# Reordering of the start of the finish stage: layer-norm transposes, row squares, bias split and temperature set-up across the scalar, vector and tensor engines

A Trainium2 kernel in raw Bass, reviewed for correctness before it was run.

## The reference

~~~python
import numpy as np
import jax
import jax.numpy as jnp
def _softmax(x, axis=-1):
    return jax.nn.softmax(x, axis=axis)
def _gelu(x):
    return jax.nn.gelu(x, approximate=True)
def _silu(x):
    return jax.nn.silu(x)
def _sigmoid(x):
    return jax.nn.sigmoid(x)
def _layernorm(x, axis=-1, eps=1e-05):
    m = jnp.mean(x, axis=axis, keepdims=True)
    v = jnp.var(x, axis=axis, keepdims=True)
    return (x - m) / jnp.sqrt(v + eps)
def _scatter_add(tgt, idx, src, axis=0):
    return tgt.at[idx].add(src)
def _segment_sum(src, seg, n):
    return jax.ops.segment_sum(src, seg, n)
kernel_name = 'mk_xattn_ffn_d1_seqx_r2_00abdd'
def setup_inputs(seed: int=0):
    np.random.seed(seed)
    _w = jnp.asarray
    def _rec_inputs():
        import jax
        import jax.numpy as jnp
        _rk = jax.random.key(seed)
        x = -0.0002928 + 1 * jax.random.normal(jax.random.fold_in(_rk, 1), (8, 224, 512), jnp.float32)
        _lenS = 224 - jax.random.randint(jax.random.fold_in(_rk, 7), (8,), 0, max(1, 224 // 4) + 1, jnp.int32)
        _lenS2 = 750 - jax.random.randint(jax.random.fold_in(_rk, 8), (8,), 0, max(1, 750 // 4) + 1, jnp.int32)
        _ctx_1024P = jax.random.normal(jax.random.fold_in(_rk, 11), (8, 16, 512), jnp.float32)
        _ctx_1024c = jax.random.dirichlet(jax.random.fold_in(_rk, 511), 0.3 * jnp.ones((16,), jnp.float32), (8, 750))
        _ctx_1024t = jnp.einsum('bsk,bkd->bsd', _ctx_1024c, _ctx_1024P)
        _ctx_1024t = _ctx_1024t * jax.lax.rsqrt(jnp.mean(jnp.square(_ctx_1024t)) + 1e-12) * 0.953939
        ctx_1024 = -1.39393e-06 + 0.999914 * (_ctx_1024t + 0.3 * jax.random.normal(jax.random.fold_in(_rk, 611), (8, 750, 512), jnp.float32))
        fside_1xSxS2_0 = 0.000675642 + 1.00031 * jax.random.normal(jax.random.fold_in(_rk, 12), (1, 224, 750), jnp.float32)
        _validS = jnp.arange(224)[None, :] < _lenS[:, None]
        _validS2 = jnp.arange(750)[None, :] < _lenS2[:, None]
        _causal = jnp.tril(jnp.ones((224, 224), dtype=bool))
        mask_BxS2_bk0 = jnp.logical_not(jnp.broadcast_to(_validS2[:, :], (8, 750)))
        return (x, ctx_1024, fside_1xSxS2_0, mask_BxS2_bk0)
    x, ctx_1024, fside_1xSxS2_0, mask_BxS2_bk0 = _rec_inputs()
    def _L0_xattn_setup():
        import jax, jax.numpy as jnp
        import numpy as np
        EMBED_DIM = 512
        NUM_HEADS = 16
        HEAD_DIM = EMBED_DIM // NUM_HEADS
        SCALING = float(HEAD_DIM * 1.0) ** (-0.5)
        NEG_INF = float(np.finfo(np.float32).min)
        key = jax.random.key(seed)
        ks = jax.random.split(key, 8)
        B, T, S, E = (2, 1024, 1024, EMBED_DIM)
        return {'query': jax.random.normal(ks[0], (B, T, E), jnp.float32), 'key': jax.random.normal(ks[1], (B, S, E), jnp.float32), 'value': jax.random.normal(ks[2], (B, S, E), jnp.float32), 'attn_bias': jax.random.normal(ks[3], (1, T, S), jnp.float32), 'key_padding_mask': jax.random.randint(ks[4], (B, S), 0, 2).astype(bool), 'in_proj_w': jax.random.normal(ks[5], (3 * E, E), jnp.float32) * E ** (-0.5), 'in_proj_b': jnp.zeros((3 * E,), jnp.float32), 'out_proj_w': jax.random.normal(ks[6], (E, E), jnp.float32) * E ** (-0.5), 'out_proj_b': jnp.zeros((E,), jnp.float32)}
    _L0_xattn_all = _L0_xattn_setup()
    _L0_xattn_in = {k: v for k, v in _L0_xattn_all.items() if k in ('in_proj_w', 'in_proj_b', 'out_proj_w', 'out_proj_b')}
    del _L0_xattn_all
    def _L0_ffn_setup():
        import jax, jax.numpy as jnp
        import numpy as np
        IN_DIM, OUT_DIM, N_PROTO, RANK = (512, 512, 32, 16)
        key = jax.random.key(seed)
        ks = jax.random.split(key, 5)
        x = jax.random.normal(ks[0], (2, 2048, IN_DIM), dtype=jnp.float32)
        prototypes = jax.random.normal(ks[1], (N_PROTO, IN_DIM), dtype=jnp.float32) * 0.02
        B = jax.random.normal(ks[2], (N_PROTO, RANK, IN_DIM), dtype=jnp.float32) * 0.02
        A = jax.random.normal(ks[3], (N_PROTO, OUT_DIM, RANK), dtype=jnp.float32) * 0.02
        bias = jnp.zeros((N_PROTO, OUT_DIM), dtype=jnp.float32)
        temp = jnp.asarray(1.0, dtype=jnp.float32)
        return {'x': x, 'prototypes': prototypes, 'B': B, 'A': A, 'bias': bias, 'temp': temp}
    _L0_ffn_all = _L0_ffn_setup()
    _L0_ffn_in = {k: v for k, v in _L0_ffn_all.items() if k in ('prototypes', 'B', 'A', 'bias', 'temp')}
    del _L0_ffn_all
    return {'x': x, 'ctx_1024': ctx_1024, 'fside_1xSxS2_0': fside_1xSxS2_0, 'mask_BxS2_bk0': mask_BxS2_bk0, 'L0_xattn_in_proj_w': _L0_xattn_in['in_proj_w'], 'L0_xattn_in_proj_b': _L0_xattn_in['in_proj_b'], 'L0_xattn_out_proj_w': _L0_xattn_in['out_proj_w'], 'L0_xattn_out_proj_b': _L0_xattn_in['out_proj_b'], 'L0_ffn_prototypes': _L0_ffn_in['prototypes'], 'L0_ffn_B': _L0_ffn_in['B'], 'L0_ffn_A': _L0_ffn_in['A'], 'L0_ffn_bias': _L0_ffn_in['bias'], 'L0_ffn_temp': _L0_ffn_in['temp']}
def reference(x, ctx_1024, fside_1xSxS2_0, mask_BxS2_bk0, L0_xattn_in_proj_w, L0_xattn_in_proj_b, L0_xattn_out_proj_w, L0_xattn_out_proj_b, L0_ffn_prototypes, L0_ffn_B, L0_ffn_A, L0_ffn_bias, L0_ffn_temp):
    import jax
    import jax.numpy as jnp
    def _L0_xattn_ref(query, key, value, attn_bias, key_padding_mask, in_proj_w, in_proj_b, out_proj_w, out_proj_b):
        import jax, jax.numpy as jnp
        import numpy as np
        EMBED_DIM = 512
        NUM_HEADS = 16
        HEAD_DIM = EMBED_DIM // NUM_HEADS
        SCALING = float(HEAD_DIM * 1.0) ** (-0.5)
        NEG_INF = float(np.finfo(np.float32).min)
        B, T, E = query.shape
        S = key.shape[1]
        H, D = (NUM_HEADS, HEAD_DIM)
        w_q, w_k, w_v = (in_proj_w[:E], in_proj_w[E:2 * E], in_proj_w[2 * E:])
        b_q, b_k, b_v = (in_proj_b[:E], in_proj_b[E:2 * E], in_proj_b[2 * E:])
        q = (query @ w_q.T + b_q).reshape(B, T, H, D)
        k = (key @ w_k.T + b_k).reshape(B, S, H, D)
        v = (value @ w_v.T + b_v).reshape(B, S, H, D)
        scores = jnp.einsum('bthd,bshd->bhts', q * SCALING, k)
        scores = scores + attn_bias[None]
        scores = jnp.where(key_padding_mask[:, None, None, :], NEG_INF, scores)
        attn = jax.nn.softmax(scores, axis=-1)
        out = jnp.einsum('bhts,bshd->bthd', attn, v).reshape(B, T, E)
        return out @ out_proj_w.T + out_proj_b
    def _L0_ffn_ref(x, prototypes, B, A, bias, temp):
        import jax, jax.numpy as jnp
        import numpy as np
        IN_DIM, OUT_DIM, N_PROTO, RANK = (512, 512, 32, 16)
        lead = x.shape[:-1]
        xf = x.reshape(-1, IN_DIM)
        x2 = jnp.sum(xf * xf, axis=1, keepdims=True)
        p2 = jnp.sum(prototypes * prototypes, axis=1)
        d2 = x2 + p2[None, :] - 2.0 * (xf @ prototypes.T)
        dists = jnp.sqrt(jnp.maximum(d2, 0.0))
        t = jnp.maximum(jnp.abs(temp), 0.1)
        w = jax.nn.softmax(-dists / t, axis=1)
        topw, topi = jax.lax.top_k(w, 2)
        topw = topw / jnp.sum(topw, axis=1, keepdims=True)
        out = jnp.zeros((xf.shape[0], OUT_DIM), dtype=xf.dtype)
        for tslot in range(2):
            idx = topi[:, tslot]
            wt = topw[:, tslot:tslot + 1]
            h = jnp.einsum('nri,ni->nr', B[idx], xf)
            y = jnp.einsum('nor,nr->no', A[idx], h) + bias[idx]
            out = out + wt * y
        return out.reshape(*lead, OUT_DIM)
    x = x + _L0_xattn_ref(_layernorm(x, axis=-1), ctx_1024, ctx_1024, fside_1xSxS2_0, mask_BxS2_bk0, L0_xattn_in_proj_w, L0_xattn_in_proj_b, L0_xattn_out_proj_w, L0_xattn_out_proj_b)
    x = x + _L0_ffn_ref(_layernorm(x, axis=-1), L0_ffn_prototypes, L0_ffn_B, L0_ffn_A, L0_ffn_bias, L0_ffn_temp)
    return x
_drawn_inputs = setup_inputs
def setup_inputs(seed=0):
    import zlib
    import numpy as np
    out = dict(_drawn_inputs(seed))
    spreads = {'L0_xattn_in_proj_b': (0.0, 0.1),
     'L0_xattn_out_proj_b': (0.0, 0.1),
     'L0_ffn_bias': (0.0, 0.1)}
    factors = {}
    for name, (base, spread) in spreads.items():
        noise = np.random.default_rng([zlib.crc32(name.encode()), seed]).standard_normal(out[name].shape)
        drawn = base * np.exp(spread * noise) if base else spread * noise
        out[name] = jnp.asarray(drawn.astype(out[name].dtype))
    for name, factor in factors.items():
        out[name] = (out[name] * factor).astype(out[name].dtype)
    return out
~~~

## The kernel before

This version passed the check below.

Parts that the change does not touch are left out, as marked.

~~~python
import itertools
import numpy as np
from contextlib import ExitStack
import concourse.bass as bass
from concourse import mybir
F32 = mybir.dt.float32
F32R = mybir.dt.float32r
U8 = mybir.dt.uint8
ALU = mybir.AluOpType
ACT = mybir.ActivationFunctionType
AX = mybir.AxisListType
P = 128
B, T, E = 8, 224, 512
S = 750
H, D = 16, 32
NP, RK = 32, 16
KT = E // P
HG = P // D
NG = H // HG
TC = 2
TW = T // TC
ST = 6
SW = S // ST
SH = (376, 374)
SO = (0, 376)
UG = HG * TC
UB = H * TC
SCALE = float(D) ** -0.5
EPS = 1e-5
FMAX = float(np.finfo(np.float32).max)
# ... lines 31 to 56 left out
HC = 376
HALF_AT = (0, S - HC)
K_AT = (0, 2)
PB = H
PAIRS = B * PB
BANKS = ST // 2
SLOTS = 6
CHUNKS_AT = (10, 11, 13, 14, PB, PB + 1, PB + 2, PB + 4, PB + 5, PB + 6, PB + 8, PB + 9)
EARLY = 3
OUT_PAIRS = ((4, 6, 7), (8, 10, 11), (12, 14, 15))
OUT_CUTS = (0, 1, 2, 5, 7, 8, 8)
SPLITS_AT = {2: 0, 5: 1, 9: 2, 13: 3}
BIASES_AT = {3: 0, 7: 1, 11: 2, 14: 3}
ATTENDED_AT = {1: 0, 4: 1, 8: 2, 12: 3}
BT = ST // 2
PIECES = (0.1, 0.28, 0.45, 0.6, 0.72)
SUM_SHARE = 0.25
MASKED = 2.0 ** 127
BIAS_MAX = 2.0 ** 126
KEYS, VALUES, QUERIES = "keys", "values", "queries"
KEY_TILES = [(KEYS, i) for i in range(2 * NG)]
VALUE_TILES = [(VALUES, s) for s in range(ST)]
QUERY_TILES = [(QUERIES, j) for j in range(NG // 2)]
FIRST_TILES = KEY_TILES + QUERY_TILES + VALUE_TILES
NEXT_TILES = [tile for half in range(2) for pair in itertools.zip_longest(
# ... lines 82 to 84 left out
NT = len(FIRST_TILES)
HALF_A_TILES = (2 * NG + NG // 2 + 3, 2 * NG)
STEPS = {KEYS: 3 * KT, VALUES: 3 * KT, QUERIES: 6 * KT}
WEIGHT = {KEYS: 171, VALUES: 231, QUERIES: 110}
X_AT = (3, 4)
# ... lines 90 to 112 left out
CUTS = [None] + [step_shares(b) for b in range(1, B)]
# ... lines 114 to 131 left out
class Shared:
    def __init__(self, nc, ctx):
        def sb(name, shape, dt=F32):
            return ctx.enter_context(nc.sbuf_tensor(name, shape, dt))
# ... lines 136 to 148 left out
        self.at_loaded = ctx.enter_context(nc.semaphore("at_loaded"))
        self.xr_loaded = ctx.enter_context(nc.semaphore("xr_loaded"))
        self.bo_loaded = ctx.enter_context(nc.semaphore("bo_loaded"))
        self.at_hi_ready = ctx.enter_context(nc.semaphore("at_hi_ready"))
        self.at_ready = ctx.enter_context(nc.semaphore("at_ready"))
        self.xb_ready = ctx.enter_context(nc.semaphore("xb_ready"))
        self.o_ready = ctx.enter_context(nc.semaphore("o_ready"))
        self.x1_ready = ctx.enter_context(nc.semaphore("x1_ready"))
        self.y2_ready = ctx.enter_context(nc.semaphore("y2_ready"))
        self.attn_stored = [ctx.enter_context(nc.semaphore(f"attn_stored{p}")) for p in range(2)]
# ... lines 159 to 161 left out
def split_attended(eng, sh, part, at_loaded, loads, b, passed):
# ... lines 163 to 166 left out
    eng.wait_ge(sh.at_hi_ready, b + 1)
    eng.tensor_tensor(lo[:, :, :], sh.at_in, hi[:, :, :].bitcast(F32), ALU.subtract).then_inc(sh.at_ready, 1)
def add_output_bias(eng, sh, bo_row, xr_loaded, loads):
    eng.wait_ge(xr_loaded, 16 * loads)
# ... lines 171 to 173 left out
def weave(nc, x, ctx_t, bias, bias_t, mask, w_in_t, b_in, bv, b_out, scratch, attn_t, w_dram, sh):
    with ExitStack() as ctx:
        def sb(name, shape, dt=F32):
            return ctx.enter_context(nc.sbuf_tensor(name, shape, dt))
        def sem(name):
            return ctx.enter_context(nc.semaphore(name))
        def ps(name, shape):
            return ctx.enter_context(nc.psum_tensor(name, shape, F32))
# ... lines 182 to 184 left out
        NBLK = 3
        MROW = NBLK * D
# ... lines 187 to 310 left out
        def _(eng):
# ... lines 312 to 335 left out
            def load_keys(n, half):
                b, g = divmod(n, NG)
                p = n % 2
                heads = slice(2 * half, 2 * half + 2)
                rows = slice(g * P + 2 * half * D, g * P + (2 * half + 2) * D)
                landed = kq_loaded[p][half]
                if n >= 2:
# ... lines 343 to 354 left out
                for j in range(NBLK):
                    eng.dma_start(k_st[p][j * D:(j + 1) * D, heads, :].bitcast(F32),
                                  scratch["k"][b, (0, 1, 0)[j], rows, :]
                                  .rearrange("(r d) s -> d r s", d=D)).then_inc(landed, 16)
                    eng.dma_start(q_st[p][j * D:(j + 1) * D, heads, :].bitcast(F32),
                                  scratch["q"][b, (0, 0, 1)[j], rows, :]
                                  .rearrange("(r d) t -> d r t", d=D)).then_inc(landed, 16)
            def store_attn(n):
# ... lines 363 to 437 left out
        def _(eng):
# ... lines 439 to 454 left out
            def split(b, f, k):
# ... lines 456 to 460 left out
                eng.wait_ge(ctx_hi_done[f], KT * b + k + 1)
                eng.tensor_tensor(ctx_lo[f][:, k, :], src, ctx_hi[f][:, k, :].bitcast(F32), ALU.subtract)\
                   .then_inc(ctx_ready[f], 1)
            def split_tile(b, n):
                kind, i = tiles_of(b)[n]
                parts = part_count(b, n)
                if kind == KEYS:
# ... lines 468 to 474 left out
                    eng.tensor_tensor(k_lo[r][:, 0:SH[f]], k_full[r][:, 0:SH[f]], k_hi[r][:, 0:SH[f]].bitcast(F32),
                                      ALU.subtract).then_inc(k_ready, 1)
                if kind == QUERIES:
                    r, before = query_staging(b, i)
# ... lines 479 to 483 left out
                    eng.tensor_tensor(q_lo[r][:, :, :], q_full[:, :, :], q_hi[r][:, :, :].bitcast(F32),
                                      ALU.subtract).then_inc(q_ready, 1)
            def load_weights(i):
                j, k = divmod(i, KT)
# ... lines 488 to 490 left out
            def split_weights(i):
# ... lines 492 to 495 left out
                eng.wait_ge(wf_hi_done, i + 1)
                eng.tensor_tensor(w_lo[j][:, k, :], wf_stage[i % 2], w_hi[j][:, k, :].bitcast(F32), ALU.subtract)\
                   .then_inc(wf_lo_done, 1)
            def root(b):
# ... lines 500 to 707 left out
        def _(eng):
            def low_tile(b, n):
                kind, i = tiles_of(b)[n]
                src = acc[n % 2]
                if kind == KEYS:
# ... lines 713 to 715 left out
                    nc.vector.scalar_tensor_tensor(
                        k_lo[r][:, 0:SH[f]], src[:, 0:SH[f]], bias_col[:, NG + g:NG + g + 1],
                        k_hi[r][:, 0:SH[f]].bitcast(F32), ALU.add, ALU.subtract).then_inc(k_ready, 1)
                elif kind == QUERIES:
                    r, before = query_staging(b, i)
                    eng.wait_ge(q_hi_ready, NG * b + 2 * i + 2)
                    for m in range(2):
                        g = 2 * i + m
                        last = nc.vector.scalar_tensor_tensor(
                            q_lo[r][:, m, :], src[:, m * T:(m + 1) * T], nbq[:, g:g + 1],
                            q_hi[r][:, m, :].bitcast(F32), ALU.add, ALU.subtract)
                    last.then_inc(q_ready, 1)
            def low_x(b, c, src):
                eng.wait_ge(xt_hi_ready, TC * b + c + 1)
                nc.vector.tensor_tensor(xt_lo[:, :, c * TW:(c + 1) * TW],
                                        src[:, 0:KT * TW].rearrange("p (k t) -> p k t", k=KT),
                                        xt_hi[:, :, c * TW:(c + 1) * TW].bitcast(F32), ALU.subtract)\
                    .then_inc(xt_ready, 1)
            def x_stats(b, c):
# ... lines 735 to 752 left out
            def normalise_rows():
                eng.wait_ge(newton_step, 4 * B + 4)
                eng.wait_ge(wf_lo_done, len(w_dram) * KT)
                for c in range(TC):
                    last = nc.vector.tensor_scalar(sh.y2[:, c, :], sh.x1_first[:, c, :], mv[:, c, 0:1],
                                                   nwt[:, 3, c:c + 1], ALU.subtract, ALU.mult)
                last.then_inc(sh.y2_ready, 1)
            def newton(b):
# ... lines 761 to 769 left out
            def normalise(b, c):
                eng.wait_ge(newton_step, 4 * b + 4)
                nc.vector.tensor_scalar(x_in[:, c, :], x_in[:, c, :], mv[:, c, 0:1], nwt[:, 3, c:c + 1],
                                        ALU.subtract, ALU.mult).then_inc(xn_ready, 1)
            def low_queries(k):
                eng.wait_ge(wq_hi_ready, k + 1)
                nc.vector.scalar_tensor_tensor(w_lo[0][:, k, :], w_stage[0][:, k, :], -SCALE,
                                               w_hi[0][:, k, :].bitcast(F32), ALU.mult, ALU.subtract)\
                    .then_inc(wq_ready, 1)
            def low_values(k):
                eng.wait_ge(wv_hi_ready, k + 1)
                nc.vector.tensor_tensor(w_lo[2][:, k, :], w_stage[2][:, k, :], w_hi[2][:, k, :].bitcast(F32),
                                        ALU.subtract).then_inc(wv_ready, 1)
            def negate_bias(c):
                eng.wait_ge(bias_loaded, 16)
# ... lines 785 to 806 left out
            def keep_signs():
                eng.wait_ge(masked_ps_ready, 1)
                nc.vector.tensor_scalar(neg_keep[:, :], out_ps[0:SW, 0:B], 1.0, None, ALU.subtract)\
                    .then_inc(keep_ready, 1)
            def negate_mean(b):
# ... lines 812 to 823 left out
            for k in range(KT):
                eng.wait_ge(wk_hi_ready, k + 1)
                nc.vector.tensor_tensor(w_lo[1][:, k, :], w_stage[1][:, k, :], w_hi[1][:, k, :].bitcast(F32),
                                        ALU.subtract).then_inc(wk_ready, 1)
                eng.wait_ge(ctx_hi_done[0], k + 1)
                nc.vector.tensor_tensor(ctx_lo[0][:, k, :], ctx_raw[:, k, :], ctx_hi[0][:, k, :].bitcast(F32),
                                        ALU.subtract).then_inc(ctx_ready[0], 1)
            eng.wait_ge(bias_col_loaded, 16)
            nc.vector.tensor_scalar(nbq[:, :], bias_col[:, 0:NG], -SCALE, None, ALU.mult).then_inc(nbq_ready, 1)
            eng.wait_ge(nbq_ready, 1)
            for n in range(NT):
# ... lines 835 to 845 left out
                if n < 2:
                    for k in range(2 * n, 2 * n + 2):
                        eng.wait_ge(ctx_hi_done[1], k + 1)
                        nc.vector.tensor_tensor(ctx_lo[1][:, k, :], ctx_raw_b[:, k, :],
                                                ctx_hi[1][:, k, :].bitcast(F32), ALU.subtract)\
                            .then_inc(ctx_ready[1], 1)
                if n == 2:
# ... lines 853 to 921 left out
        def _(eng):
# ... lines 923 to 925 left out
            PASSES = ((0, 0), (0, 1), (1, 0))
# ... lines 927 to 1099 left out
def finish(nc, x, attn_t, b_out, protos, protos_t, f_bias, temp, out, sh):
    with ExitStack() as ctx:
        def sb(name, shape, dt=F32):
            return ctx.enter_context(nc.sbuf_tensor(name, shape, dt))
        def sem(name):
            return ctx.enter_context(nc.semaphore(name))
        def ps(name, shape):
            return ctx.enter_context(nc.psum_tensor(name, shape, F32))
        PM = P // RK
        MT = NP // PM
# ... lines 1110 to 1115 left out
        p2 = sb("p2", [NP, 1])
        bst_raw = sb("bst_raw", [P, E])
        bst_hi = sb("bst_hi", [P, E], F32R)
        bst = sb("bst", [P, E], F32R)
        temp_col = sb("temp_col", [TW, 1])
        t_neg = sb("t_neg", [TW, 1])
# ... lines 1122 to 1130 left out
        yt_lo = sb("yt_lo", [P, KT, T], F32R)
        stats = sb("stats2", [TW, TC, 6])
        mv = sb("mv2", [TW, TC, 2])
        veps = sb("veps2", [TW, TC])
        sd = sb("sd2", [TW, TC])
        rstd = sb("rstd2", [TW, TC])
        nwt = sb("nwt2", [TW, 4, TC])
        x2 = sb("x2", [TW, TC])
        dot = sb("dot", [NP, T])
        d2 = sb("d2", [TW, TC, NP])
        dist = sb("dist", [TW, TC, NP])
        near = sb("near", [TW, TC, NP])
        top = sb("top", [TW, TC, 8])
        top_at = sb("top_at", [TW, TC, 8], mybir.dt.uint32)
        top_f = sb("top_f", [TW, TC, 2])
        gap = sb("gap", [TW, TC])
        ez = sb("ez", [TW, TC])
        ez1 = sb("ez1", [TW, TC])
        wt = sb("wt", [TW, 2, TC])
        pick = sb("pick", [TW, 2, TC, NP])
        route = sb("route", [TW, TC, NP])
        route_st = sb("route_st", [TW, TC, 4, NP], F32R)
        route_wide = sb("route_wide", [TW, TC, NP, RK])
        route_t = sb("route_t", [P, T], F32R)
        h_sb = sb("h_sb", [P, MT, T])
        gated = sb("gated", [P, MT, T])
        g_hi = sb("g_hi", [P, MT, T], F32R)
        g_lo = sb("g_lo", [P, MT, T], F32R)
        y_out = [sb(f"y_out{c}", [TW, E]) for c in range(TC)]
        big = [ps(f"big{c}", [P, 512]) for c in range(TC)]
        tr = [ps(f"tr{c}", [P, 512]) for c in range(TC)]
        dot_ps = ps("dot_ps", [P, 512])
        route_ps = ps("route_ps", [P, 512])
        h_ps = [ps(f"h_ps{j}", [P, 512]) for j in range(2)]
        pt_loaded = sem("pt_loaded")
        protos_loaded = sem("protos_loaded")
        small_loaded = sem("small_loaded")
        bst_ready = sem("bst_ready")
        small_step = sem("small_step")
        small_ready = sem("small_ready")
        pt_ready = sem("pt_ready")
        p2_ready = sem("p2_ready")
        passed = sem("passed3")
        at_more_loaded = sem("at_more_loaded")
        xr_more_loaded = sem("xr_more_loaded")
        bo_row_loaded = sem("bo_row_loaded")
        iota_ready = sem("iota_ready")
        o_ready, x1_ready, y2_ready = sh.o_ready, sh.x1_ready, sh.y2_ready
        ln_step = sem("ln_step3")
        veps_ready = sem("veps_ready3")
        sd_ready = sem("sd_ready3")
        x2_ready = sem("x2_ready")
        yt_ps_ready = sem("yt_ps_ready")
        yt_hi_ready = sem("yt_hi_ready")
        yt_ready = sem("yt_ready")
        dot_ps_ready = sem("dot_ps_ready")
        dot_ready = sem("dot_ready")
        dot_t_ready = sem("dot_t_ready")
        d2_ready = sem("d2_ready")
        dist_ready = sem("dist_ready")
        top_step = sem("top_step")
        gap_ready = sem("gap_ready")
        ez_ready = sem("ez_ready")
        route_ready = sem("route_ready")
        route_st_ready = sem("route_st_ready")
        wide_ready = sem("wide_ready")
        route_ps_ready = sem("route_ps_ready")
        route_t_ready = sem("route_t_ready")
        wide_ps_ready = sem("wide_ps_ready")
        h_ps_ready = sem("h_ps_ready")
        h_ready = sem("h_ready")
        gated_ready = sem("gated_ready")
        g_hi_ready = sem("g_hi_ready")
        g_ready = sem("g_ready")
        y_ps_ready = sem("y_ps_ready")
        y_ready = sem("y_ready")
        tail_gated = sem("tail_gated")
# ... lines 1208 to 1210 left out
        TOPS = 10
        LAST = B - 1
        block = ctx.enter_context(nc.Block())
        @block.sync
        def _(eng):
# ... lines 1216 to 1219 left out
                    eng.wait_ge(y_ready, 1 + TC * b + c + 1)
                    eng.dma_start(out[b, c * TW:(c + 1) * TW, :], y_out[c][:, :]).then_inc(y_stored[c], 16)
            eng.dma_start(pt_stage[:, :, :], protos_t.rearrange("(k p) n -> p k n", p=P)).then_inc(pt_loaded, 16)
            eng.dma_start(protos_sb[:, :], protos).then_inc(protos_loaded, 16)
            for r in range(4):
                eng.dma_start(bst_raw[r * NP:(r + 1) * NP, :], f_bias).then_inc(small_loaded, 16)
            eng.dma_start(temp_col[:, :], temp.partition_broadcast(TW)).then_inc(small_loaded, 16)
            for b in range(B):
                store(b)
            for c in range(TC):
                eng.wait_ge(y_stored[c], 1 + 16 * B)
        @block.gpsimd
        def _(eng):
            eng.iota(iota[:, :], [[1, NP]], 0, 0, allow_small_or_imprecise_dtypes=True).then_inc(iota_ready, 1)
            def load(b):
                eng.wait_ge(at_ready, b)
                eng.wait_ge(xb_ready, b)
                load_attended(eng, sh, x, attn_t, b, at_more_loaded, xr_more_loaded)
            def split(b):
                eng.wait_ge(o_ready, TC * b)
                eng.wait_ge(y2_ready, b - EARLY)
                split_attended(eng, sh, (at_hi, at_lo), at_more_loaded, b - EARLY, b, passed)
                eng.wait_ge(x1_ready, TC * b)
                add_output_bias(eng, sh, bo_row[:, :], xr_more_loaded, b - EARLY)
            eng.dma_start(bo_row[:, :], b_out.partition_broadcast(TW)).then_inc(bo_row_loaded, 16)
            for p in range(2):
                eng.wait_ge(sh.attn_stored[p], 1 + 16 * B * NG // 2)
            eng.wait_ge(bo_row_loaded, 16)
            for b in range(EARLY + 1, B):
                load(b)
                split(b)
        @block.scalar
        def _(eng):
            for started in (wide_ready, g_hi_ready, x2_ready):
                eng.sem_inc(started, 1)
            def deviation(b):
                eng.wait_ge(veps_ready, b)
                nc.scalar.activation(sd[:, :], veps[:, :], ACT.Sqrt).then_inc(sd_ready, 1)
            def norm(b):
                eng.wait_ge(y2_ready, b + 1)
                for c in range(TC):
                    eng.wait_ge(yt_ps_ready, TC * b + c + 1)
                    nc.scalar.activation(yt_hi[:, :, c * TW:(c + 1) * TW],
                                         tr[c][:, 0:KT * TW].rearrange("p (k t) -> p k t", k=KT),
                                         ACT.Copy).then_inc(yt_hi_ready, 1)
                for c in range(TC):
                    eng.wait_ge(x2_ready, 1 + TC * b + c)
                    nc.scalar.activation(squares[:, :], y2[:, c, :], ACT.Square,
                                         accum_out=x2[:, c:c + 1]).then_inc(x2_ready, 1)
            def copy_h(b, j):
                eng.wait_ge(h_ps_ready, 2 * b + j + 1)
                nc.scalar.activation(h_sb[:, 2 * j:2 * j + 2, :],
                                     h_ps[j][:, 0:2 * T].rearrange("p (m t) -> p m t", m=2),
                                     ACT.Copy).then_inc(h_ready, 1)
            def distance_root(b):
                eng.wait_ge(d2_ready, b + 1)
                nc.scalar.activation(dist[:, :, :], d2[:, :, :], ACT.Sqrt).then_inc(dist_ready, 1)
            def second_weight(b):
                eng.wait_ge(gap_ready, b + 1)
                nc.scalar.activation(ez[:, :], gap[:, :], ACT.Exp, scale=inv_t[:, 0:1]).then_inc(ez_ready, 1)
            def widen_route(b):
                eng.wait_ge(route_ready, b + 1)
                nc.scalar.activation(route_wide[:, :, :, :],
                                     route[:, :, :].unsqueeze(3).broadcast_to([TW, TC, NP, RK]),
                                     ACT.Copy).then_inc(wide_ready, 1)
            def route_turned(b):
                eng.wait_ge(route_ps_ready, 1 + b + 1)
                nc.scalar.activation(route_t[:, :], route_ps[:, 0:T], ACT.Copy).then_inc(route_t_ready, 1)
            def experts(b):
                eng.wait_ge(gated_ready, b + 1)
                nc.scalar.activation(g_hi[:, :, :], gated[:, :, :], ACT.Copy).then_inc(g_hi_ready, 1)
            norm(0)
            eng.wait_ge(pt_loaded, 16)
            nc.scalar.activation(pt_hi[:, :, :], pt_stage[:, :, :], ACT.Copy).then_inc(small_step, 1)
            eng.wait_ge(protos_loaded, 16)
            nc.scalar.activation(proto_squares[:, :], protos_sb[:, :], ACT.Square, accum_out=p2[:, :])\
                .then_inc(p2_ready, 1)
            eng.wait_ge(p2_ready, 1)
            deviation(1)
            eng.wait_ge(small_loaded, 16 * 5)
            nc.scalar.activation(bst_hi[:, :], bst_raw[:, :], ACT.Copy).then_inc(bst_ready, 1)
            distance_root(0)
            eng.wait_ge(small_ready, 1)
            second_weight(0)
            copy_h(0, 0)
            copy_h(0, 1)
            widen_route(0)
            norm(1)
            for b in range(LAST):
                projecting = b + EARLY + 2 < B
                route_turned(b)
                experts(b)
                if b + 2 < B:
                    deviation(b + 2)
                if not projecting:
                    copy_h(b + 1, 0)
                distance_root(b + 1)
                second_weight(b + 1)
                if projecting:
                    copy_h(b + 1, 0)
                copy_h(b + 1, 1)
                widen_route(b + 1)
                if b + 2 < B:
                    norm(b + 2)
            eng.wait_ge(y_ps_ready, TC * (LAST - 1) + 1)
            for c in range(TC):
                eng.wait_ge(tail_gated, c + 1)
                if c == 1:
                    eng.wait_ge(y_ps_ready, TC * LAST)
                nc.scalar.activation(g_hi[:, :, c * TW:(c + 1) * TW], gated[:, :, c * TW:(c + 1) * TW], ACT.Copy)\
                    .then_inc(tail_g_hi, 1)
            route_turned(LAST)
        @block.vector
        def _(eng):
            for started in (y_ready,):
                eng.sem_inc(started, 1)
            def small_first():
                eng.wait_ge(small_step, 1)
                nc.vector.tensor_tensor(pt_lo[:, :, :], pt_stage[:, :, :], pt_hi[:, :, :].bitcast(F32), ALU.subtract)\
                    .then_inc(pt_ready, 1)
            def small_later():
                eng.wait_ge(bst_ready, 1)
                for r in range(4):
                    rows = slice(r * NP, (r + 1) * NP)
                    if r % 2 == 0:
                        nc.vector.tensor_copy(bst[rows, :], bst_hi[rows, :].bitcast(F32))
                    else:
                        nc.vector.tensor_tensor(bst[rows, :], bst_raw[rows, :], bst_hi[rows, :].bitcast(F32),
                                                ALU.subtract)
                nc.vector.tensor_scalar(t_neg[:, :], temp_col[:, :], -1.0, 0.1, ALU.mult, ALU.max)\
                    .then_inc(small_step, 1)
                eng.wait_ge(small_step, 2)
                nc.vector.tensor_tensor(t_abs[:, :], temp_col[:, :], t_neg[:, :], ALU.max).then_inc(small_step, 1)
                eng.wait_ge(small_step, 3)
                nc.vector.reciprocal(inv_t[:, :], t_abs[:, :]).then_inc(small_ready, 1)
                eng.wait_ge(iota_ready, 1)
            def residual(b, c):
                if c == 0:
                    eng.wait_ge(xb_ready, b + 1)
                eng.wait_ge(o_ready, TC * b + c + 1)
                nc.vector.tensor_tensor(x1_of(b)[:, c, :], big[c][0:TW, :], xb[:, c, :], ALU.add)\
                    .then_inc(x1_ready, 1)
            def x1_of(b):
                return sh.x1_first[:, TC * b:TC * (b + 1), :] if b < EARLY else x1[:, b - EARLY, :, :]
            def norm(b):
                eng.wait_ge(x1_ready, TC * (b + 1))
                layer_norm_stats(nc, eng, x1_of(b), stats, mv, veps, ln_step, 9 * (b - 1), passed)\
                    .then_inc(veps_ready, 1)
            def normalise(b):
                eng.wait_ge(sd_ready, b)
                rsqrt_refined(nc, eng, sd, veps, rstd, nwt, ln_step, 9 * (b - 1) + 4)
                eng.wait_ge(x2_ready, 1 + TC * b)
                for c in range(TC):
                    last = nc.vector.tensor_scalar(y2[:, c, :], x1_of(b)[:, c, :], mv[:, c, 0:1],
                                                   nwt[:, 3, c:c + 1], ALU.subtract, ALU.mult)
                last.then_inc(y2_ready, 1)
            def yt_low(b):
                for c in range(TC):
                    eng.wait_ge(yt_hi_ready, TC * b + c + 1)
                    nc.vector.tensor_tensor(yt_lo[:, :, c * TW:(c + 1) * TW],
                                            tr[c][:, 0:KT * TW].rearrange("p (k t) -> p k t", k=KT),
                                            yt_hi[:, :, c * TW:(c + 1) * TW].bitcast(F32), ALU.subtract)\
                        .then_inc(yt_ready, 1)
            def routing_dot(b):
                eng.wait_ge(dot_ps_ready, b + 1)
                nc.vector.tensor_scalar(dot[:, :], dot_ps[0:NP, 0:T], -2.0, p2[:, 0:1], ALU.mult, ALU.add)\
                    .then_inc(dot_ready, 1)
            def routing(b):
# ... lines 1388 to 1400 left out
                eng.wait_ge(top_step, n + 3)
                nc.vector.tensor_tensor(gap[:, :], top[:, :, 1], top[:, :, 0], ALU.subtract).then_inc(gap_ready, 1)
                for c in range(TC):
                    nc.vector.max_index(top_at[:, c, :], top[:, c, :], near[:, c, :]).then_inc(top_step, 1)
                eng.wait_ge(top_step, n + 5)
                nc.vector.tensor_copy(top_f[:, :, :], top_at[:, :, 0:2]).then_inc(top_step, 1)
            def routing_weights(b):
                n = TOPS * b
                eng.wait_ge(ez_ready, b + 1)
# ... lines 1410 to 1430 left out
                nc.vector.tensor_tensor(route_st[:, :, 2:4, :], route[:, :, :].unsqueeze(2).broadcast_to(two),
                                        route_st[:, :, 0:2, :].bitcast(F32), ALU.subtract)\
                    .then_inc(route_st_ready, 1)
            def gate(b):
                eng.wait_ge(h_ready, 2 * b + 2)
                eng.wait_ge(g_hi_ready, 1 + b)
                for c in range(TC):
                    eng.wait_ge(wide_ps_ready, TC * b + c + 1)
                    last = nc.vector.tensor_tensor(gated[:, :, c * TW:(c + 1) * TW],
                                                   big[c][:, 0:MT * TW].rearrange("p (m t) -> p m t", m=MT),
                                                   h_sb[:, :, c * TW:(c + 1) * TW], ALU.mult)
                last.then_inc(gated_ready, 1)
            def gated_low(b):
                eng.wait_ge(g_hi_ready, 1 + b + 1)
                nc.vector.tensor_tensor(g_lo[:, :, :], gated[:, :, :], g_hi[:, :, :].bitcast(F32), ALU.subtract)\
                    .then_inc(g_ready, 1)
            def result(b, c):
                eng.wait_ge(y_ps_ready, TC * b + c + 1)
                eng.wait_ge(y_stored[c], 1 + 16 * b)
                nc.vector.tensor_tensor(y_out[c][:, :], h_ps[c][0:TW, :], x1_of(b)[:, c, :], ALU.add)\
                    .then_inc(y_ready, 1)
            def tail_gate(c):
                eng.wait_ge(h_ready, 2 * LAST + 2)
                eng.wait_ge(wide_ps_ready, TC * LAST + c + 1)
                nc.vector.tensor_tensor(gated[:, :, c * TW:(c + 1) * TW],
                                        big[c][:, 0:MT * TW].rearrange("p (m t) -> p m t", m=MT),
                                        h_sb[:, :, c * TW:(c + 1) * TW], ALU.mult).then_inc(tail_gated, 1)
            def tail_low(c):
                eng.wait_ge(tail_g_hi, c + 1)
                nc.vector.tensor_tensor(g_lo[:, :, c * TW:(c + 1) * TW], gated[:, :, c * TW:(c + 1) * TW],
                                        g_hi[:, :, c * TW:(c + 1) * TW].bitcast(F32), ALU.subtract)\
                    .then_inc(tail_g, 1)
            yt_low(0)
            small_first()
            norm(1)
            residual(EARLY, 0)
            residual(EARLY, 1)
            eng.wait_ge(p2_ready, 1)
            routing_dot(0)
            normalise(1)
            small_later()
            routing(0)
            residual(EARLY + 1, 0)
            residual(EARLY + 1, 1)
            routing_weights(0)
            yt_low(1)
            for b in range(LAST):
                ahead = b + EARLY + 2
                if b:
                    result(b - 1, 1)
                gate(b)
                routing_dot(b + 1)
                if b + 2 < B:
                    norm(b + 2)
                gated_low(b)
                if ahead < B:
                    residual(ahead, 0)
                routing(b + 1)
                if ahead < B:
                    residual(ahead, 1)
                if b + 2 < B:
                    normalise(b + 2)
                routing_weights(b + 1)
                result(b, 0)
                if b + 2 < B:
                    yt_low(b + 2)
            tail_gate(0)
            tail_gate(1)
            tail_low(0)
            result(LAST - 1, 1)
            tail_low(1)
            for c in range(TC):
                result(LAST, c)
        @block.tensor
        def _(eng):
            for started in (route_ps_ready,):
                eng.sem_inc(started, 1)
            def three_passes(out_ap, left, right, tiles, first=True, last=True):
                n = 0
                for k in range(tiles):
                    for a, c in ((0, 0), (0, 1), (1, 0)):
                        ins = nc.tensor.matmul(out_ap, left(a, k), right(c, k), start=(first and n == 0),
                                               stop=(last and n == 3 * tiles - 1))
                        n += 1
# ... lines 1515 to 1526 left out
            def transpose_y(b):
                eng.wait_ge(y2_ready, b + 1)
                for c in range(TC):
# ... lines 1530 to 1532 left out
                    last.then_inc(yt_ps_ready, 1)
            def distances(b):
                eng.wait_ge(yt_ready, TC * (b + 1))
                three_passes(dot_ps[0:NP, 0:T], lambda a, k: (pt_hi, pt_lo)[a][:, k, :],
# ... lines 1537 to 1559 left out
                    if b < LAST:
                        eng.wait_ge(x1_ready, TC * min(b + EARLY + 1, LAST) + c + 1)
                    else:
                        eng.wait_ge(gated_ready, LAST)
                    for m in range(MT):
                        last = nc.tensor.transpose(
                            big[c][:, m * TW:(m + 1) * TW],
                            route_wide[:, c, m * PM:(m + 1) * PM, :].rearrange("t n r -> t (n r)"),
                            ident[0:TW, 0:TW])
                    last.then_inc(wide_ps_ready, 1)
                eng.wait_ge(route_st_ready, 2 * b + 2)
                for c in range(TC):
                    last = nc.tensor.transpose(route_ps[:, c * TW:(c + 1) * TW],
                                               route_st[:, c, :, :].rearrange("t r n -> t (r n)").bitcast(F32),
                                               ident[0:TW, 0:TW])
                last.then_inc(route_ps_ready, 1)
            def up(b, c, m0=0, m1=MT):
                if m0 == 0:
                    if b < LAST:
                        eng.wait_ge(h_ready, 2 * (b + 1) + c + 1)
                        eng.wait_ge(g_ready, b + 1)
                    else:
                        eng.wait_ge(y_ready, 1 + TC * (LAST - 1) + c + 1)
                        eng.wait_ge(tail_g, c + 1)
                three_passes(h_ps[c][0:TW, :],
                             lambda a, k: (g_hi, g_lo)[a][:, m0 + k, c * TW:(c + 1) * TW],
                             lambda a, k: (w_hi, w_lo)[a][2][:, m0 + k, :], m1 - m0, first=(m0 == 0), last=False)
                if m1 == MT:
                    eng.wait_ge(route_t_ready, b + 1)
                    nc.tensor.matmul(h_ps[c][0:TW, :], route_t[:, c * TW:(c + 1) * TW], bst[:, :],
                                     start=False, stop=True).then_inc(y_ps_ready, 1)
            transpose_y(0)
            for c in range(TC):
                project_out(EARLY, c)
            eng.wait_ge(pt_ready, 1)
            distances(0)
            down(0, 0, 0)
            transpose_dot(0)
            for c in range(TC):
                project_out(EARLY + 1, c)
            down(0, 0, 1)
            down(0, 1, 0)
            down(0, 1, 1)
            transpose_y(1)
            eng.wait_ge(small_ready, 1)
            for b in range(LAST):
                ahead = b + EARLY + 2
                transpose_routes(b)
                distances(b + 1)
                if ahead < B:
                    project_out(ahead, 0)
                    transpose_dot(b + 1)
                    project_out(ahead, 1)
                    down(b + 1, 0, 0)
                else:
                    down(b + 1, 0, 0)
                    transpose_dot(b + 1)
                down(b + 1, 0, 1)
                down(b + 1, 1, 0)
                down(b + 1, 1, 1)
                up(b, 0)
                if b + 2 < B:
                    transpose_y(b + 2)
                    up(b, 1)
                else:
                    up(b, 1, 0, 2)
                    transpose_routes(LAST)
                    up(b, 1, 2, MT)
            for c in range(TC):
                up(LAST, c)
def build(nc, x, ctx_t, bias, bias_t, mask, w_in_t, b_in, bv, w_out_t, b_out, protos, protos_t, fb_t, fa_t, f_bias, temp,
          out):
    scratch = {
        "q": nc.dram_tensor("q_parts", [B, 2, E, T], F32, kind="Internal").ap(),
        "k": nc.dram_tensor("k_parts", [B, 2, E, S], F32, kind="Internal").ap(),
        "v": nc.dram_tensor("v_all", [B, NG, SW, ST, P], F32, kind="Internal").ap(),
        "zeros": nc.dram_tensor("zero_row", [1, HG, T], F32, kind="Internal").ap(),
        "mask": nc.dram_tensor("mask_rows", [B, S], F32, kind="Internal").ap(),
    }
    attn_t = nc.dram_tensor("attn_t", [B, E, T], F32, kind="Internal").ap()
    with ExitStack() as ctx:
        sh = Shared(nc, ctx)
        weave(nc, x, ctx_t, bias, bias_t, mask, w_in_t, b_in, bv, b_out, scratch, attn_t, (w_out_t, fb_t, fa_t), sh)
        finish(nc, x, attn_t, b_out, protos, protos_t, f_bias, temp, out, sh)
def kernel(**inputs):
    import concourse.bacc as bacc
    from concourse.bass_utils import run_bass_kernel_spmd
# ... lines 1647 to 1668 left out
    for name, a in laid.items():
        a = np.ascontiguousarray(a)
        arrays[f"in_{name}"] = a
        args.append(nc.dram_tensor(f"in_{name}", a.shape, mybir.dt.from_np(a.dtype), kind="ExternalInput").ap())
    out = nc.dram_tensor("out", (B, T, E), F32, kind="ExternalOutput").ap()
# ... lines 1674 to 1677 left out
~~~

## The change

The change shortens the pipeline fill of `finish`. Batch 1's transposed normalised rows are produced earlier, and `distances(1)` moves ahead of the first `transpose_routes`. Scalar's `norm` is split into `yt_high` and `row_squares` so each can be placed separately. `small_later` is split into `temperature` and `bias_parts`, so the bias split leaves the critical path and gets its own semaphore, `bst_parts_ready`.

~~~diff
--- before.py
+++ after.py
@@ -1165,8 +1165,9 @@
         pt_loaded = sem("pt_loaded")
         protos_loaded = sem("protos_loaded")
         small_loaded = sem("small_loaded")
         bst_ready = sem("bst_ready")
+        bst_parts_ready = sem("bst_parts_ready")
         small_step = sem("small_step")
         small_ready = sem("small_ready")
         pt_ready = sem("pt_ready")
         p2_ready = sem("p2_ready")
@@ -1254,15 +1255,16 @@
                 eng.sem_inc(started, 1)
             def deviation(b):
                 eng.wait_ge(veps_ready, b)
                 nc.scalar.activation(sd[:, :], veps[:, :], ACT.Sqrt).then_inc(sd_ready, 1)
-            def norm(b):
+            def yt_high(b):
                 eng.wait_ge(y2_ready, b + 1)
                 for c in range(TC):
                     eng.wait_ge(yt_ps_ready, TC * b + c + 1)
                     nc.scalar.activation(yt_hi[:, :, c * TW:(c + 1) * TW],
                                          tr[c][:, 0:KT * TW].rearrange("p (k t) -> p k t", k=KT),
                                          ACT.Copy).then_inc(yt_hi_ready, 1)
+            def row_squares(b):
                 for c in range(TC):
                     eng.wait_ge(x2_ready, 1 + TC * b + c)
                     nc.scalar.activation(squares[:, :], y2[:, c, :], ACT.Square,
                                          accum_out=x2[:, c:c + 1]).then_inc(x2_ready, 1)
@@ -1287,9 +1289,10 @@
                 nc.scalar.activation(route_t[:, :], route_ps[:, 0:T], ACT.Copy).then_inc(route_t_ready, 1)
             def experts(b):
                 eng.wait_ge(gated_ready, b + 1)
                 nc.scalar.activation(g_hi[:, :, :], gated[:, :, :], ACT.Copy).then_inc(g_hi_ready, 1)
-            norm(0)
+            yt_high(0)
+            row_squares(0)
             eng.wait_ge(pt_loaded, 16)
             nc.scalar.activation(pt_hi[:, :, :], pt_stage[:, :, :], ACT.Copy).then_inc(small_step, 1)
             eng.wait_ge(protos_loaded, 16)
             nc.scalar.activation(proto_squares[:, :], protos_sb[:, :], ACT.Square, accum_out=p2[:, :])\
@@ -1298,14 +1301,15 @@
             deviation(1)
             eng.wait_ge(small_loaded, 16 * 5)
             nc.scalar.activation(bst_hi[:, :], bst_raw[:, :], ACT.Copy).then_inc(bst_ready, 1)
             distance_root(0)
+            yt_high(1)
             eng.wait_ge(small_ready, 1)
             second_weight(0)
+            row_squares(1)
             copy_h(0, 0)
+            widen_route(0)
             copy_h(0, 1)
-            widen_route(0)
-            norm(1)
             for b in range(LAST):
                 projecting = b + EARLY + 2 < B
                 route_turned(b)
                 experts(b)
@@ -1319,9 +1323,10 @@
                     copy_h(b + 1, 0)
                 copy_h(b + 1, 1)
                 widen_route(b + 1)
                 if b + 2 < B:
-                    norm(b + 2)
+                    yt_high(b + 2)
+                    row_squares(b + 2)
             eng.wait_ge(y_ps_ready, TC * (LAST - 1) + 1)
             for c in range(TC):
                 eng.wait_ge(tail_gated, c + 1)
                 if c == 1:
@@ -1336,17 +1341,20 @@
             def small_first():
                 eng.wait_ge(small_step, 1)
                 nc.vector.tensor_tensor(pt_lo[:, :, :], pt_stage[:, :, :], pt_hi[:, :, :].bitcast(F32), ALU.subtract)\
                     .then_inc(pt_ready, 1)
-            def small_later():
+            def bias_parts():
                 eng.wait_ge(bst_ready, 1)
                 for r in range(4):
                     rows = slice(r * NP, (r + 1) * NP)
                     if r % 2 == 0:
-                        nc.vector.tensor_copy(bst[rows, :], bst_hi[rows, :].bitcast(F32))
+                        last = nc.vector.tensor_copy(bst[rows, :], bst_hi[rows, :].bitcast(F32))
                     else:
-                        nc.vector.tensor_tensor(bst[rows, :], bst_raw[rows, :], bst_hi[rows, :].bitcast(F32),
-                                                ALU.subtract)
+                        last = nc.vector.tensor_tensor(bst[rows, :], bst_raw[rows, :], bst_hi[rows, :].bitcast(F32),
+                                                       ALU.subtract)
+                last.then_inc(bst_parts_ready, 1)
+            def temperature():
+                eng.wait_ge(small_loaded, 16 * 5)
                 nc.vector.tensor_scalar(t_neg[:, :], temp_col[:, :], -1.0, 0.1, ALU.mult, ALU.max)\
                     .then_inc(small_step, 1)
                 eng.wait_ge(small_step, 2)
                 nc.vector.tensor_tensor(t_abs[:, :], temp_col[:, :], t_neg[:, :], ALU.max).then_inc(small_step, 1)
@@ -1467,14 +1475,15 @@
             residual(EARLY, 1)
             eng.wait_ge(p2_ready, 1)
             routing_dot(0)
             normalise(1)
-            small_later()
+            temperature()
             routing(0)
+            yt_low(1)
             residual(EARLY + 1, 0)
+            routing_weights(0)
             residual(EARLY + 1, 1)
-            routing_weights(0)
-            yt_low(1)
+            bias_parts()
             for b in range(LAST):
                 ahead = b + EARLY + 2
                 if b:
                     result(b - 1, 1)
@@ -1594,19 +1603,21 @@
             eng.wait_ge(pt_ready, 1)
             distances(0)
             down(0, 0, 0)
             transpose_dot(0)
+            transpose_y(1)
             for c in range(TC):
                 project_out(EARLY + 1, c)
             down(0, 0, 1)
             down(0, 1, 0)
             down(0, 1, 1)
-            transpose_y(1)
-            eng.wait_ge(small_ready, 1)
+            distances(1)
+            eng.wait_ge(bst_parts_ready, 1)
             for b in range(LAST):
                 ahead = b + EARLY + 2
                 transpose_routes(b)
-                distances(b + 1)
+                if b:
+                    distances(b + 1)
                 if ahead < B:
                     project_out(ahead, 0)
                     transpose_dot(b + 1)
                     project_out(ahead, 1)
~~~

## The check

The check is the build for the chip, then a run in the instruction-level simulator with its race detector on. The run must end, and the outputs must be finite and agree with the reference within bounds. The ways it can end:

A. it passes
B. a data race: two accesses to the same memory (SBUF, PSUM or DRAM) that nothing orders, a PSUM bank conflict among them
C. a semaphore race: a wait that different increments can meet, or an increment or clear that is not ordered with a wait and can change what the wait sees
D. deadlock or hang: instructions wait on each other for ever, whether the build finds the cycle, the simulator stops, or the run times out
E. NaN or inf turns up in an output or on the way
F. wrong values: finite, but they differ from the reference by more than the check allows
G. a read of memory that was never written or still holds another tile's data, or an access out of bounds
H. the build refuses the kernel: no space, an operand or instruction that the hardware rules do not allow, or a check of the builder such as low-precision accumulation
I. the chip stops the program with an error

## The review, before the run

**`yt_hi` / `yt_lo` reuse (least trusted).** Both are single buffers. `yt_lo = sb("yt_lo", [P, KT, T], F32R)` covers one batch, and `yt_hi` is indexed the same way with no batch or parity index.

- Writers: scalar `yt_high(b)` and vector `yt_low(b)`.
- Readers on tensor: `distances(b)` and the four `down(b, j, i)` calls. The body of `down` is not shown. It fills `h_ps[j][:, 0:2 * T]` with (expert, rank) on partitions and tokens on the free axis, so it must stream the transposed rows with the E dimension on partitions. Only `yt_hi`/`yt_lo` visibly hold that.

Before overwriting, `yt_high(b)` waits only on `y2_ready >= b + 1` and `yt_ps_ready >= TC * b + c + 1`. Neither names the readers of the previous batch. The protection was tensor program order: `transpose_y(1)` followed `down(0, 1, 1)`, so `yt_ps_ready` reaching 3 meant every `down(0, ...)` had finished. The steady loop still does this, with `transpose_y(b + 2)` after `down(b + 1, 1, 1)`.

The new prologue runs `down(0, 0, 0)`, `transpose_dot(0)`, `transpose_y(1)`, `project_out(4, 0..1)`, then `down(0, 0, 1)`, `down(0, 1, 0)`, `down(0, 1, 1)`. Now `yt_ps_ready` reaches 3 and 4 with three of the four `down(0)` groups still to issue.

Other edges into scalar's `yt_high(1)`:
- It follows `distance_root(0)`, which waits `d2_ready >= 1`. That comes from vector `routing(0)` after `transpose_dot(0)`, which also precedes the three groups.
- `y2_ready >= 2` comes from `normalise(1)`, earlier still.
- `copy_h(0, 0)` and `copy_h(0, 1)`, whose `h_ps_ready` waits would have covered the downs, come after `yt_high(1)`.

Vector's `yt_low(1)` waits only for `yt_hi_ready` 3 and 4, so `yt_lo` is exposed too. Nothing orders the batch-1 writes against the batch-0 reads. Scalar can write during `project_out(4, ...)`, so the downs would likely read batch 1's rows and give wrong `h` for batch 0. The race detector should object first.

**x2 and y2.** `row_squares(1)` overwrites `x2`, which `routing(0)` uses to form `d2`. It follows `distance_root(0)` and `second_weight(0)`, so `d2_ready` and `gap_ready` cover it. It needs `x2_ready` 3 then 4; the initial 1 plus two from `row_squares(0)` gives 3. `normalise(2)` follows `yt_low(1)` and waits `x2_ready >= 5`. Safe.

**tr banks.** `transpose_y(1)` waits `y2_ready >= 2`, and `normalise(1)` follows `yt_low(0)` on vector, so batch 0's reads of `tr` are finished. Safe.

**dot_ps.** `distances(1)` waits `yt_ready >= 4`, from `yt_low(1)`, which follows `routing_dot(0)` and `routing(0)`. Safe. `if b:` prevents a second `distances(1)`, so `dot_ps_ready` still counts once per batch.

**bst.** `bias_parts` waits `bst_ready`, and its fourth write increments `bst_parts_ready`. Tensor waits for it before the loop, so `up` reads finished data.

**temperature.** `small_loaded >= 80` covers all five loads. `small_step` was already at least 1 through `small_first`, so the wait for 2 needs `t_neg`. The `iota_ready` wait remains.

**big banks.** `residual(4, 1)` moves after `routing_weights(0)`, but `transpose_routes(0)` still waits `x1_ready` 9 and 10.

**Deadlock.** `yt_low(1)` needs `yt_high(1)`, which needs `transpose_y(1)`, which needs `normalise(1)`; all precede their waiters. `widen_route(0)` needs `routing_weights(0)`, which needs `project_out(4, 0)` and `second_weight(0)`, both available. No cycle found.

**Numerics and operand rules.** Operations, dtypes and shapes are unchanged.

Chances: A 5, B 86, C 2, D 2, E 0.5, F 3, G 0.5, H 0.5, I 0.5.

Forecast: B.

## The result

The version failed with a data race.

~~~text
RaceCondition: Single-core race (core 0)
READ(yt_hi) without proper synchronization with prior op WRITE(yt_hi) which is Activation instruction #876, but this READ is only synchronized with Activation instructions through #873.
Prior Instruction I-11988 : ACT Activation wait:S[yt_ps_ready]>=3 out=[dt.float32r@yt_hi_set:[[896, 128], [224, 4], [1, 112]]] in=[dt.float32@tr0_set:[[512, 128], [1, 448]], 0, 1, 0] func=ActivationFunctionType.Copy  update:S[yt_hi_ready]++1
Current Instruction I-12932 :  PE Matmult out=[dt.float32@h_ps0_set+224:[[512, 128], [1, 224]]] in=[dt.float32r@yt_hi_set:[[896, 128], [1, 224]], dt.float32r@w_hi1_set+128:[[2048, 128], [1, 128]]] start_tensor_calc=True stop_tensor_calc=False tile_size=(128, 128) tile_position=(0, 0) 
~~~

## The repair

A later version passed the same check. Against the failing version:

~~~diff
--- before.py
+++ after.py
@@ -1296,25 +1296,25 @@
             nc.scalar.activation(pt_hi[:, :, :], pt_stage[:, :, :], ACT.Copy).then_inc(small_step, 1)
             eng.wait_ge(protos_loaded, 16)
             nc.scalar.activation(proto_squares[:, :], protos_sb[:, :], ACT.Square, accum_out=p2[:, :])\
                 .then_inc(p2_ready, 1)
             eng.wait_ge(p2_ready, 1)
             deviation(1)
             eng.wait_ge(small_loaded, 16 * 5)
             nc.scalar.activation(bst_hi[:, :], bst_raw[:, :], ACT.Copy).then_inc(bst_ready, 1)
             distance_root(0)
-            yt_high(1)
+            copy_h(0, 0)
             eng.wait_ge(small_ready, 1)
             second_weight(0)
+            yt_high(1)
+            copy_h(0, 1)
+            widen_route(0)
             row_squares(1)
-            copy_h(0, 0)
-            widen_route(0)
-            copy_h(0, 1)
             for b in range(LAST):
                 projecting = b + EARLY + 2 < B
                 route_turned(b)
                 experts(b)
                 if b + 2 < B:
                     deviation(b + 2)
                 if not projecting:
                     copy_h(b + 1, 0)
                 distance_root(b + 1)
@@ -1472,21 +1472,21 @@
             small_first()
             norm(1)
             residual(EARLY, 0)
             residual(EARLY, 1)
             eng.wait_ge(p2_ready, 1)
             routing_dot(0)
             normalise(1)
             temperature()
             routing(0)
+            routing_weights(0)
             yt_low(1)
             residual(EARLY + 1, 0)
-            routing_weights(0)
             residual(EARLY + 1, 1)
             bias_parts()
             for b in range(LAST):
                 ahead = b + EARLY + 2
                 if b:
                     result(b - 1, 1)
                 gate(b)
                 routing_dot(b + 1)
                 if b + 2 < B:
@@ -1598,24 +1598,24 @@
                     nc.tensor.matmul(h_ps[c][0:TW, :], route_t[:, c * TW:(c + 1) * TW], bst[:, :],
                                      start=False, stop=True).then_inc(y_ps_ready, 1)
             transpose_y(0)
             for c in range(TC):
                 project_out(EARLY, c)
             eng.wait_ge(pt_ready, 1)
             distances(0)
             down(0, 0, 0)
             transpose_dot(0)
+            down(0, 0, 1)
+            down(0, 1, 0)
+            down(0, 1, 1)
             transpose_y(1)
             for c in range(TC):
                 project_out(EARLY + 1, c)
-            down(0, 0, 1)
-            down(0, 1, 0)
-            down(0, 1, 1)
             distances(1)
             eng.wait_ge(bst_parts_ready, 1)
             for b in range(LAST):
                 ahead = b + EARLY + 2
                 transpose_routes(b)
                 if b:
                     distances(b + 1)
                 if ahead < B:
                     project_out(ahead, 0)
~~~

## Which parts matter

Each of these was run through the same check:

- the repair without its part at lines 1305 to 1311 (from `yt_high(1)`) of the failing version: passed the check
- the repair without its part at lines 1481 to 1483 (from `yt_low(1)`) of the failing version: passed the check
- only the part of the repair at lines 1305 to 1311 (from `yt_high(1)`) of the failing version: failed with a data race ("RaceCondition: Single-core race (core 0) / WRITE(yt_hi) without proper synchronization with prior op READ(yt_hi) which is PE instruction #5057, but this WRITE is only synchronized with PE instructions through #5042. / Prior Instruction I-12958 :  PE Matmult out=[dt.float32@h_ps1_set+224:[[512, 128], [1, 224]]] in=[dt.float32r@yt_hi_set:[[896, 128], [1, 224]], dt.float32r@w_lo1_set+384:[[2048, 128], [1, 128]]] start_tensor_calc=False stop_tensor_calc=False tile_size=(128, 128) tile_position=(0, 0) ")
- only the part of the repair at lines 1610 to 1612 (from `down(0, 0, 1)`) of the failing version: deadlocked ("DeadlockException: Deadlock detected! / simulate(): machine quiescent with 17 timeline(s) still parked — deadlock: /   core 0 I-11861: parked on SemWait { wait: SyncWait { sync_type: semaphore, id: 248, ant_name: Some("y_ready"), wait_mode: sem_ge_imm, wait_value: Some(2), wait_reg: None }, receive_overhead_ns: 0 }")
- the repair without its part at lines 1607 to 1607 (from `transpose_y(1)`) of the failing version: deadlocked ("DeadlockException: Deadlock detected! / simulate(): machine quiescent with 37 timeline(s) still parked — deadlock: /   core 0 I-11861: parked on SemWait { wait: SyncWait { sync_type: semaphore, id: 248, ant_name: Some("y_ready"), wait_mode: sem_ge_imm, wait_value: Some(2), wait_reg: None }, receive_overhead_ns: 0 }")
- only the part of the repair at lines 1481 to 1483 (from `yt_low(1)`) of the failing version: failed with a data race, as before

## Why

`yt_hi` is one buffer. Its declaration is left out, but the code indexes it without a batch and the tool message gives it rows of 896 elements, which is `KT * T`, the size of `yt_lo = sb("yt_lo", [P, KT, T], F32R)`. Scalar's `yt_high(b)` overwrites it after two waits, `y2_ready >= b + 1` and `yt_ps_ready >= TC * b + c + 1`. Neither wait counts the reads of the previous batch. What protected those reads was code order.

In the passing kernel there were two guards. Tensor placed `transpose_y(1)` after `down(0, 1, 1)`, so `yt_ps_ready` could reach 3 only after every batch-0 `down`. Scalar placed `norm(1)` after `copy_h(0, 0)` and `copy_h(0, 1)`, which wait for `h_ps_ready` 1 and 2. The change removed both. `transpose_y(1)` moved ahead of `project_out(EARLY + 1, c)` and three of the four `down(0, ...)` calls. `yt_high(1)` moved ahead of both copies.

The message can be counted out. The write waits for `S[yt_ps_ready]>=3`, which is `TC * 1 + 0 + 1`, so it is `yt_high(1)` with `c = 0`. The read writes `h_ps0_set+224`, takes weights from `w_hi1_set+128` and has `start_tensor_calc=True`. That fits the first matmul of a `down(b, 0, 1)`. Batch 1's `down` calls follow `distances(1)`, whose wait `yt_ready >= 4` orders them after the write, so this is `down(0, 0, 1)`. It has synchronised with Activation only through #873, and the write is #876. The write is reported as the prior operation, so in that run the simulator reached batch 1's write before batch 0's read.

The cure is the tensor part of the repair. It puts `down(0, 0, 1)`, `down(0, 1, 0)` and `down(0, 1, 1)` back in front of `transpose_y(1)`. The increments that carry `yt_ps_ready` to 3 and 4 now come from instructions behind every batch-0 read in the tensor queue. `yt_high(1)` therefore waits for those reads, and `yt_low(1)` follows it through `yt_hi_ready`. This is a real ordering; it does not merely quiet the check.

The runs agree:

- The repair without its scalar part passed, and so did the repair without its vector part. Each can be left out while the other stays, and the tensor move is common to both.
- The vector part alone left the race as it was.
- The scalar part alone still raced, now as a write after an unsynchronised read. Putting `copy_h(0, 0)` before `yt_high(1)` moved the covered point to #5042. With 12 matmuls per `down` (three passes over `KT = 4`), #5057 is 15 later: the 12 of `down(0, 1, 0)` and the third of `down(0, 1, 1)`. Its operands, `w_lo1_set+384` and `yt_hi`, fit that third pass. So `copy_h(0, 0)` guards only the `h_ps0` half.

The two deadlocks say nothing about the race. In both variants the three later `down(0, ...)` calls are deleted and not put back. In code order, `copy_h(0, 0)` waits for `h_ps_ready`, `gate(0)` waits for `h_ready >= 2`, and `result(0, 0)` comes after `gate(0)` and raises `y_ready`. The parked wait `y_ready >= 2` fits `store(0)` at the end of that chain. The holder is the missing `down`.

Splitting `small_later`, `bst_parts_ready` and the earlier `distances(1)` stay in the repaired version and have nothing to do with the fault.

Not settled: the tensor move with neither other part was not run. Keeping the early `transpose_y(1)` but placing `yt_high(1)` after `copy_h(0, 1)` was not run. The matching exposure of `yt_lo` follows from the code; no message names it.

## On a chip

It could do harm: the Trainium skill's "Trainium Architecture — The Big Picture" says the engines run in parallel, synchronise only through semaphores, and that unsynchronised access to the same memory is a real hazard. Batch 0's remaining `down` matmuls could read batch 1's rows from `yt_hi`, giving wrong expert activations that depend on timing. This rests on that page and on the code's missing wait; no chip run is shown.

## The review in hindsight

The review named the buffer, the writer, the readers and the cause, and it chose the right letter. The deciding step was to ask what the waits of `yt_high` count and then look for the readers in them: "Neither names the readers of the previous batch." From there it found the old guard in tensor program order and checked whether the new prologue kept it: "Now `yt_ps_ready` reaches 3 and 4 with three of the four `down(0)` groups still to issue."

It then tried the remaining paths into `yt_high(1)`, through `d2_ready` and `y2_ready`, and noticed that the two `copy_h` calls that might have covered the reads had moved behind it. Half of that second guard need not do: the run with only the scalar part shows that `copy_h(0, 0)` alone is not enough.

The body of `down` was left out. The review said so and inferred the `yt_hi` read from the layout; the tool's matmul operands bear the inference out.

## What to carry to other kernels

When instructions are reordered across engines, list for each single-buffered tile the last reader of the old contents on each engine and the wait that holds back the next writer. If the wait counts a different event, such as a transpose in the reader's queue, the protection lives in code order, and moving that event ahead of the reads removes it. A wait on one of several consumers need not cover the reads of the later ones: with `copy_h(0, 0)` first, the reads feeding the other bank still raced.
